# A change to a kernel

A Trainium2 kernel in raw Bass. Each change is traced through the code before it is run; then its result is given, and at the end why.

## The inputs

The reference program's inputs, by name, type and shape:

~~~text
x: float32 [32, 64, 256]
ctx_2048: float32 [32, 64, 256]
g_xattn: float32 [1]
g_ffn: float32 [1]
L0_xattn_gamma: float32 []
L0_ffn_router_weight: float32 [16, 256]
L0_ffn_router_bias: float32 [16]
L0_ffn_gate_up_proj: float32 [16, 256, 512]
L0_ffn_gate_up_proj_bias: float32 [16, 512]
L0_ffn_down_proj: float32 [16, 256, 256]
L0_ffn_down_proj_bias: float32 [16, 256]
~~~

## The kernel

This version passes the check below. Parts that the changes do not touch are left out, as marked.

~~~python
from contextlib import ExitStack
import concourse.bass as bass
from concourse import mybir
F32 = mybir.dt.float32
BF16 = mybir.dt.bfloat16
U32 = mybir.dt.uint32
I32 = mybir.dt.int32
ALU = mybir.AluOpType
ACT = mybir.ActivationFunctionType
AX = mybir.AxisListType
IndexOnAxis = bass.IndirectOffsetOnAxis
P = 128
EPS = 1e-5
ALPHA = 1.702
LIMIT = 7.0
HEADS = 8
TOPK = 4
MROW = 96
MB_PARTS = 3
def flamingo_gated_kernel(nc, x, ctx_in, g_xattn, g_ffn, gamma, router_w, router_b,
                          gate_up, gate_up_b, down, down_b, out):
    NB, CH, L = x.shape
    DH = CH // HEADS
    E, H, F2 = gate_up.shape
    D = F2 // 2
    TOK = NB * CH
    NT = TOK // P
    PAIRS = 2 * HEADS
    HC = H // P
    SCALE = float(DH) ** -0.5
    NPROD = 6
    STK = NPROD * DH
    REGION = P + TOK
    ROWS = E * REGION + P
    YSLOTS = 12
    PW = H + E
    MT = (TOK * TOPK - E) // P + E
    MWORDS = (MT + 5) // 4
    SKIP = 2 * TOK * TOPK
# ... lines 40 to 43 left out
    stacks = nc.dram_tensor("stacks", [NT, 2 * NPROD, P, L], BF16, kind="Internal").ap()
    att_raw = nc.dram_tensor("att_raw", [NB * 2, P, L], F32, kind="Internal").ap()
    rden_dram = nc.dram_tensor("rden_dram", [NB * HEADS, L], F32, kind="Internal").ap()
    xd = nc.dram_tensor("xd", [ROWS, PW], F32, kind="Internal").ap()
    yd = nc.dram_tensor("yd", [TOPK * TOK, H], F32, kind="Internal").ap()
    with ExitStack() as stack:
        def sb(name, shape, dt):
            return stack.enter_context(nc.sbuf_tensor(name, shape, dt))
        def sem(name):
            return stack.enter_context(nc.semaphore(name))
        bank = [stack.enter_context(nc.psum_tensor(f"bank{i}", [P, 512], F32)) for i in range(8)]
        S1, ST = bank[0:2], bank[2:4]
        PV, MVB, HB, RB = bank[4:8]
        GU, XTB, ATB, YB = bank[0:2], bank[2], bank[3], bank[4:6]
        wgu = sb("wgu", [P, E, HC, F2], F32)
        wdn = sb("wdn", [P, E, HC, H], F32)
        xs = sb("xs", [P, NT, L], F32)
# ... lines 61 to 70 left out
        qf = work[:, 5632:5888]
# ... lines 72 to 76 left out
        ysb = work[:, o:o + 4 * H].rearrange("p (s f) -> p s f", s=4)
        o += 4 * H
        xT = work[:, o:o + 2 * H].rearrange("p (s f) -> p s f", s=2)
        o += 2 * H
        actT = work[:, o:o + 2 * D].rearrange("p (s f) -> p s f", s=2)
        o += 2 * D
        gub = work[:, o:o + 2 * F2].rearrange("p (s f two) -> p s f two", s=2, two=2)
        o += 2 * F2
        glu = work[:, o:o + 2 * D].rearrange("p (s f) -> p s f", s=2)
        o += 2 * D
        act = work[:, o:o + 2 * D].rearrange("p (s f) -> p s f", s=2)
        assert o + 2 * D <= 7680
        yk = area[:].rearrange("p (s k f) -> p s k f", s=YSLOTS, k=TOPK)
        st1 = sb("st1", [P, 6], F32)
        mv1 = sb("mv1", [P, 2, 2], F32)
        rs1 = sb("rs1", [P, 2, 2], F32)
        st2 = sb("st2", [P, 6], F32)
        mv2 = sb("mv2", [P, 2, 2], F32)
        rs2 = sb("rs2", [P, 2, 2], F32)
        mx = sb("mx", [P, 2, PAIRS], F32)
        mrem = sb("mrem", [P, 2, PAIRS], F32)
        mpart = sb("mpart", [P, 2, MB_PARTS, PAIRS], BF16)
        mT = sb("mT", [MB_PARTS * PAIRS, 2, P], BF16)
        nat = sb("nat", [P, 2, L], F32)
        den = sb("den", [P, 2, 32], F32)
        rden = sb("rden", [P, 2, 32], F32)
        rdb = sb("rdb", [P, L], F32)
        pay = sb("pay", [P, 2, PW], F32)
        hT = sb("hT", [P, HC, P], F32)
        zpay = sb("zpay", [P, PW], F32)
        wr = sb("wr", [P, HC, E], F32)
        wr_nat = sb("wr_nat", [E, H], F32)
        br = sb("br", [P, E], F32)
        lg = sb("lg", [P, E], F32)
# ... lines 111 to 124 left out
        minus_half = sb("minus_half", [P, 1], F32)
        ident = sb("ident", [P, P], F32)
        identb = sb("identb", [P, P], BF16)
        before = sb("before", [P, P], BF16)
# ... lines 129 to 137 left out
        cnt, tiles_of, ends, begins, base, started, done, held = (sb(n, [P, E], F32) for n in
            ("cnt", "tiles_of", "ends", "begins", "base", "started", "done", "held"))
        cnti = sb("cnti", [P, 2, E], I32)
        sums = work[:, 4096:4096 + E * E].rearrange("p (a e) -> p a e", a=E)
        ntab = sb("ntab", [P, 4], F32)
        etab = sb("etab", [1, 4 * MWORDS + 2], F32)
        word = sb("word", [1, MWORDS], F32)
        tab_row = sb("tab_row", [1, MT], I32)
        tab_word = sb("tab_word", [1, MWORDS], I32)
        idxc = sb("idxc", [P, 4], U32)
        names = """passed x_in small_in w_in bias_in consts gates_ready wr_T wr_ready
            stats1 var1 var2 rstd1 q_ready k1_ready q1_ready kr_ready rem_ready k2_ready q2_ready split_ready stats1_link
            scores scores_T max_ready exp_ready pv_ready mpart_ready mpart_link m_T m_T_copied
            v_T v_T_copied o_copied rden_ready x1_ready x1_link stats2 stats2_link rstd2 h_ready h_T
            h_T_copied logits route_link route1 ranks route2 scattered counts table_link tile_rows_ready tile_rows_T table_ready stacks_set half_set zpay_set late_link late_consts
            x_T x_T_copied gu_ready act_T act_T_copied y_ready y_copied biased gate_ready sig_ready act_link
            act_ready dest_ready wts_link wts_ready exp_w fin_ready rd_out zero_in x_in_next x_in_late setup_link sum_link pow_link""".split()
        S = {n: sem(n) for n in names}
        parts_out = [sem(f"parts_out{i}") for i in range(2)]
        stk_in = [sem(f"stk_in{i}") for i in range(4)]
        mrow_in = [sem(f"mrow_in{i}") for i in range(4)]
        cs_in = [sem(f"cs_in{i}") for i in range(2)]
        cv_in = [sem(f"cv_in{i}") for i in range(2)]
        o_out = sem("o_out")
        nat_in = [sem(f"nat_in{i}") for i in range(2)]
        rdb_in = sem("rdb_in")
        sc_out = [sem(f"sc_out{i}") for i in range(2)]
        xt_in = [sem(f"xt_in{i}") for i in range(4)]
        y_out = [sem(f"y_out{i}") for i in range(4)]
        yk_in = [sem(f"yk_in{i}") for i in range(YSLOTS)]
        fin_out = sem("fin_out")
        class Step:
            def __init__(self, half, odd):
                self.half, self.odd, self.loop = half, odd, not isinstance(half, int)
            def on(self, lag):
                return self.loop or 0 <= 2 * self.half + self.odd - lag < NT
            def tile(self, lag):
                a, odd = divmod(self.odd - lag, 2)
                return 2 * self.half + 2 * a + odd, self.half + a, odd
            def least(self, v, small):
                return self.loop or v >= small
        LAST = NT + 5
        def steps(eng, body):
            for t in range(-2, 6):
                body(Step(t // 2, t % 2))
            with eng.Fori(3, 7) as half:
                body(Step(half, 0))
                body(Step(half, 1))
            for t in range(14, LAST):
                body(Step(t // 2, t % 2))
        def wait(eng, step, s, v):
            if step.least(v, 1):
                eng.wait_ge(s, v)
        def settle(eng):
            eng.sem_inc(S["passed"], 1)
        def chain(eng, s, per, u):
            count = [0]
            def link(ins):
                count[0] += 1
                assert count[0] <= per
                ins.then_inc(s, 1)
                eng.wait_ge(s, u * per + count[0])
            return link
        def chunk_loop(eng, body):
            for i in range(-1, 4):
                body(i // 4, i % 4)
            last = (MT - 1) // 4
            with eng.Fori(1, last) as quarter:
                for r in range(4):
                    body(quarter, r)
            for i in range(4 * last, MT + 2):
                body(i // 4, i % 4)
        def etile(quarter, r, lag):
            a, slot = divmod(r - lag, 4)
            i = 4 * quarter + 4 * a + slot
            return i, quarter + a, slot, (not isinstance(i, int)) or 0 <= i < MT
        def tile_rows(rows, u):
            return rows[bass.ds(P * u, P)].rearrange("(a d) l -> d a l", d=DH)
        def experts_of(eng, quarter):
            held_word = eng.value_load(tab_word[0:1, bass.ds(quarter, 1)], min_val=0, max_val=2 ** 24 - 1)
            return lambda k: (held_word >> (4 * (k + 2))) & (E - 1)
        block = stack.enter_context(nc.Block())
        @block.sync
        def _(sp):
            sp.dma_start(xs[:, 0], tile_rows(x_rows, 0)).then_inc(S["x_in"], 16)
            sp.dma_start(cs[:, 0], tile_rows(ctx_rows, 0)).then_inc(cs_in[0], 16)
            sp.dma_start(xs[:, 1], tile_rows(x_rows, 1)).then_inc(S["x_in"], 16)
            for t in (2, 3):
                sp.dma_start(xs[:, t], tile_rows(x_rows, t)).then_inc(S["x_in_next"], 16)
            sp.dma_start(gates[:, 0:1], g_xattn.rearrange("(a b) -> a b", a=1).to_broadcast([P, 1])).then_inc(S["small_in"], 16)
            sp.dma_start(gates[:, 1:2], g_ffn.rearrange("(a b) -> a b", a=1).to_broadcast([P, 1])).then_inc(S["small_in"], 16)
# ... lines 229 to 231 left out
            def stack_read(s, u, uh, r, b):
                sp.wait_ge(parts_out[r], 48 * (uh + 1))
                settle(sp)
                wait(sp, s, S["scores_T"], PAIRS * (u - 2) + HEADS * (b + 1))
                settle(sp)
                src = stacks[bass.ds(u, 1)].rearrange("o (two i) (d a) l -> (o i d) two a l", two=2, a=PAIRS)
                slot = 2 * r + b
                sp.dma_start(stk[0:STK, slot], src[:, :, HEADS * b:HEADS * (b + 1)]).then_inc(stk_in[slot], 16)
            def bias_load(to, rows, four):
                some = slice(4 * four, 4 * four + 4)
                sp.dma_start(to[:, some], rows[some].unsqueeze(0).to_broadcast([P, 4, rows.shape[1]])).then_inc(S["bias_in"], 16)
            def slot_bias(slot):
                sp.wait_ge(S["scores_T"], HEADS * (2 * NT - 3 + slot))
                bias_load(bias_gu, gate_up_b, slot)
            def body(s):
                t = None if s.loop else 2 * s.half + s.odd
                if s.on(3):
                    u, uh, r = s.tile(3)
# ... lines 250 to 253 left out
                if s.on(0):
                    stack_read(s, *s.tile(0), 1)
                if t == 0:
                    for v in range(4, NT):
                        sp.dma_start(xs[:, v], tile_rows(x_rows, v)).then_inc(S["x_in_late"], 16)
                if s.on(-2) and (s.loop or t > -2):
                    u, uh, r = s.tile(-2)
# ... lines 261 to 265 left out
                if s.on(-1):
                    u, uh, r = s.tile(-1)
# ... lines 268 to 278 left out
                if s.on(3):
                    u, uh, r = s.tile(3)
# ... lines 281 to 286 left out
                if s.on(2):
                    u, uh, r = s.tile(2)
# ... lines 289 to 293 left out
                    sp.dma_start(den[:, r], src[DH].rearrange("a (s i) -> a s i", s=8)).then_inc(nat_in[r], 16)
                    wait(sp, s, S["x1_ready"], u - 1)
                    settle(sp)
                    sp.dma_start(nat[:, r], src[0:DH]).then_inc(nat_in[r], 16)
                if t == NT + 2:
                    slot_bias(3)
                if s.on(-1):
                    if t == -1:
                        sp.wait_ge(S["stacks_set"], 2)
                    stack_read(s, *s.tile(-1), 0)
                if t == NT:
                    bias_load(bias_dn, down_b, 0)
                if s.on(0):
                    expert = s.tile(0)[0]
# ... lines 308 to 313 left out
                if t in range(4):
                    sp.wait_ge(S["zpay_set"], 1)
                    to = xd[4 * t * REGION:4 * (t + 1) * REGION].rearrange("(e r) f -> r e f", e=4)
                    sp.dma_start(to[0:P], zpay[:].unsqueeze(1).to_broadcast([P, 4, PW])).then_inc(S["zero_in"], 16)
                if t == 4:
                    sp.dma_start(xd[E * REGION:ROWS], zpay[:]).then_inc(S["zero_in"], 16)
                if t == NT - 2:
                    bias_load(bias_dn, down_b, 1)
# ... lines 322 to 327 left out
            sp.wait_ge(S["tile_rows_ready"], 1)
            sp.wait_ge(S["zero_in"], 16 * (E // 4 + 1))
            for r in range(2):
                sp.wait_ge(sc_out[r], 16 * TOPK * NT // 2)
            def expert_loads(quarter, r):
                i, iq, slot, on = etile(quarter, r, -1)
                if on:
                    if not isinstance(iq, int) or iq >= 1:
                        sp.wait_ge(S["x_T"], i - 3)
                        sp.wait_ge(S["dest_ready"], i - 3)
                    row = sp.value_load(tab_row[0:1, bass.ds(i, 1)], min_val=0, max_val=ROWS - P)
                    sp.dma_start(xt[:, slot], xd[bass.ds(row, P)]).then_inc(xt_in[slot], 16)
# ... lines 340 to 345 left out
            for u in range(NT):
                sp.wait_ge(S["fin_ready"], u + 1)
                if u + YSLOTS < NT:
                    sp.dma_start(yk[:, u], yv[u + YSLOTS]).then_inc(yk_in[u], 16)
                sp.dma_start(tile_rows(out_rows, u), xs[:, u]).then_inc(fin_out, 16)
            sp.wait_ge(fin_out, 16 * NT)
        @block.gpsimd
        def _(pool):
            nc.gpsimd.memset(minus_half[:], -0.5).then_inc(S["half_set"], 1)
            pool.wait_ge(S["half_set"], 1)
            nc.gpsimd.memset(stk[:, :, 0].bitcast(F32), 0.0).then_inc(S["stacks_set"], 1)
            nc.gpsimd.memset(zpay[:, 0:H], 0.0)
            nc.gpsimd.memset(zpay[:, H:PW].bitcast(U32), SKIP).then_inc(S["zpay_set"], 1)
            def constants():
# ... lines 360 to 369 left out
                nc.gpsimd.iota(iota_i[:, 0], pattern=[[0, TOPK], [1, E]], base=0, channel_multiplier=0)
                nc.gpsimd.iota(iota_i[:, 1], pattern=[[TOK, TOPK], [0, E]], base=0, channel_multiplier=0)
                nc.gpsimd.iota(iota_i[:, 2], pattern=[[0, TOPK], [REGION, E]], base=P, channel_multiplier=0)
                link(nc.gpsimd.iota(tok_i[:], pattern=[[P, NT]], base=0, channel_multiplier=1))
                nc.gpsimd.tensor_copy(iota_f[:], iota_i[:])
                link(nc.gpsimd.tensor_copy(tok_f[:], tok_i[:]))
                nc.gpsimd.tensor_copy(tok_f[:], tok_f[:]).then_inc(S["consts"], 1)
                pool.wait_ge(S["consts"], 1)
                nc.gpsimd.memset(etab[:], 0.0)
                nc.gpsimd.memset(upto[:], 1.0)
                nc.gpsimd.tensor_scalar(minus_row[:], tok_f[:, 0:1], float(-P), float(-P), ALU.mult, ALU.add)
                nc.gpsimd.tensor_copy(tile_no[:], tok_f[:, 0:1]).then_inc(S["late_link"], 1)
                pool.wait_ge(S["late_link"], 1)
                nc.gpsimd.affine_select(out=upto[:], in_=upto[:], compare_op=ALU.is_ge, fill=0.0, base=0,
                                        pattern=[[1, E], [-1, E]], channel_multiplier=0).then_inc(S["late_consts"], 1)
            def rstd(rs, u, r, got, done):
                pool.wait_ge(got, u + 1)
                settle(pool)
                nc.gpsimd.tensor_tensor(rs[:, r, 1:2], rs[:, r, 0:1], minus_half[:], ALU.pow).then_inc(done, 1)
            def max_parts(s, b):
                n = 2 * s.tile(0)[0] + b
                b = b % 2
                pool.wait_ge(S["max_ready"], HEADS * (n + 1))
                link = chain(pool, S["mpart_link"], 3, n)
                wait(pool, s, S["m_T"], n - 1)
                settle(pool)
                link(nc.gpsimd.tensor_copy(mpart[:, b, 0], mx[:, b]))
                link(nc.gpsimd.tensor_tensor(mrem[:, b], mx[:, b], mpart[:, b, 0], ALU.subtract))
                settle(pool)
                link(nc.gpsimd.tensor_copy(mpart[:, b, 1], mrem[:, b]))
                nc.gpsimd.tensor_tensor(mpart[:, b, 2], mrem[:, b], mpart[:, b, 1], ALU.subtract).then_inc(S["mpart_ready"], 1)
            def scatter_rows(s, choices):
                u, uh, r = s.tile(5)
                pool.wait_ge(S["route2"], u + 1)
                settle(pool)
                for k in choices:
                    nc.gpsimd.indirect_dma_start(out=xd, out_offset=IndexOnAxis(slots[:, r, k:k + 1], 0),
                                                 in_=pay[:, r], in_offset=None).then_inc(sc_out[r], 16)
            def body(s):
                t = None if s.loop else 2 * s.half + s.odd
                tail = not s.loop and t > NT
                if t == -1:
                    constants()
                if s.on(1):
                    max_parts(s, -1)
                if s.on(4):
                    u, uh, r = s.tile(4)
                    rstd(rs2, u, r, S["var2"], S["rstd2"])
                if s.on(5):
                    scatter_rows(s, range(TOPK) if tail else (0,))
                if s.on(-2):
                    u, uh, r = s.tile(-2)
                    pool.wait_ge(S["k1_ready"], u + 1)
                    nc.gpsimd.tensor_tensor(kr[:], cs[:, r], parts[:, r, K1], ALU.subtract).then_inc(S["kr_ready"], 1)
                    rstd(rs1, u, r, S["var1"], S["rstd1"])
                if s.on(0):
                    max_parts(s, 0)
                if s.on(3):
                    u, uh, r = s.tile(3)
                    pool.wait_ge(nat_in[r], 32 * (uh + 1))
                    pool.wait_ge(rdb_in, 16 * (u + 1))
                    link = chain(pool, S["x1_link"], 1, u)
                    link(nc.gpsimd.tensor_tensor(nat[:, r], nat[:, r], rdb[:], ALU.mult))
                    nc.gpsimd.tensor_tensor(xs[:, u], xs[:, u], nat[:, r], ALU.add).then_inc(S["x1_ready"], 1)
                if s.on(-2):
                    u, uh, r = s.tile(-2)
                    pool.wait_ge(S["q1_ready"], u + 1)
                    nc.gpsimd.tensor_tensor(qf[:], qf[:], parts[:, r, Q1], ALU.subtract).then_inc(S["rem_ready"], 1)
                if s.on(5) and not tail:
                    scatter_rows(s, (1,))
                if s.on(-2):
                    u, uh, r = s.tile(-2)
                    pool.wait_ge(S["k2_ready"], u + 1)
                    nc.gpsimd.tensor_tensor(parts[:, r, K3], kr[:], parts[:, r, K2], ALU.subtract)
                    pool.wait_ge(S["q2_ready"], u + 1)
                    nc.gpsimd.tensor_tensor(parts[:, r, Q3], qf[:], parts[:, r, Q2], ALU.subtract).then_inc(S["split_ready"], 1)
                if s.on(5) and not tail:
                    scatter_rows(s, (2, 3))
            steps(pool, body)
            def scatter(quarter, r):
                i, iq, slot, on = etile(quarter, r, 2)
                if on:
                    pool.wait_ge(S["y_copied"], i + 1)
                    settle(pool)
                    nc.gpsimd.indirect_dma_start(out=yd, out_offset=IndexOnAxis(idxc[:, slot:slot + 1], 0),
                                                 in_=ysb[:, slot], in_offset=None, bounds_check=TOPK * TOK - 1,
                                                 oob_is_err=False).then_inc(y_out[slot], 16)
            chunk_loop(pool, scatter)
        @block.scalar
        def _(act_e):
            def body(s):
# ... lines 461 to 466 left out
                for b in range(2):
                    for j in range(HEADS):
                        if s.on(1):
                            u = s.tile(1)[0]
                            n = PAIRS * u + HEADS * b + j
                            act_e.wait_ge(S["scores_T"], n + 1)
                            wait(act_e, s, S["pv_ready"], 2 * (2 * u + b - 1) + j // 4 + 1)
                            nc.scalar.activation(prob[:, j], ST[j % 2][:], ACT.Exp, scale=SCALE).then_inc(S["exp_ready"], 1)
                        at = HEADS * b + j
                        if s.on(-2):
                            u, uh, r = s.tile(-2)
                            if at == 5:
                                act_e.wait_ge(cs_in[r], 16 * (uh + 1))
                                wait(act_e, s, parts_out[r], 48 * uh)
                                wait(act_e, s, S["split_ready"], u)
                                nc.scalar.copy(parts[:, r, K1], cs[:, r]).then_inc(S["k1_ready"], 1)
                            if at == 10:
                                act_e.wait_ge(S["q_ready"], u + 1)
                                nc.scalar.copy(parts[:, r, Q1], qf[:]).then_inc(S["q1_ready"], 1)
                            if at == 9:
                                act_e.wait_ge(S["kr_ready"], u + 1)
                                nc.scalar.copy(parts[:, r, K2], kr[:]).then_inc(S["k2_ready"], 1)
                            if at == 13:
                                act_e.wait_ge(S["rem_ready"], u + 1)
                                nc.scalar.copy(parts[:, r, Q2], qf[:]).then_inc(S["q2_ready"], 1)
                        if at == 8 and s.on(0):
                            t, th, r = s.tile(0)
                            act_e.wait_ge(S["v_T"], t + 1)
                            wait(act_e, s, S["pv_ready"], 4 * (t - 1))
                            nc.scalar.copy(vt[:, r, :, :, 0:DH],
                                           HB[:, 0:2 * P].rearrange("p (c j v) -> p c j v", c=2, j=PAIRS)).then_inc(S["v_T_copied"], 1)
                        if j == 3 and (s.on(0) if b else s.on(1)):
                            n = 2 * s.tile(0)[0] + b - 1
                            rm = (b - 1) % 2
                            slot = (2 * s.odd + b - 1) % 4
                            act_e.wait_ge(S["m_T"], n + 1)
                            wait(act_e, s, mrow_in[(slot - 2) % 4], 16 * ((s.half if 2 * s.odd + b - 1 >= 0 else s.half - 1) + (1 if slot >= 2 else 0)))
                            nc.scalar.copy(mT[:, rm], MVB[0:MB_PARTS * PAIRS, 0:P // 2].bitcast(BF16)).then_inc(S["m_T_copied"], 1)
                        if j == 3 and (s.on(1) if b else s.on(2)):
                            n = 2 * s.tile(0)[0] + b - 3
                            act_e.wait_ge(S["pv_ready"], 2 * (n + 1))
                            wait(act_e, s, o_out, 16 * n)
                            nc.scalar.copy(osb[:], PV[:]).then_inc(S["o_copied"], 1)
                        if j == 4:
                            if s.on(0) if b else s.on(1):
                                n = 2 * s.tile(0)[0] + b - 1
# ... lines 513 to 515 left out
                            if s.on(1) if b else s.on(2):
                                n = 2 * s.tile(0)[0] + b - 3
# ... lines 518 to 520 left out
                        if at == 7 and s.on(4):
                            u = s.tile(4)[0]
                            act_e.wait_ge(S["h_T"], u + 1)
                            wait(act_e, s, S["logits"], u)
                            nc.scalar.copy(hT[:], HB[:, 2 * P:4 * P].rearrange("p (c q) -> p c q", c=HC)).then_inc(S["h_T_copied"], 1)
            steps(act_e, body)
            act_e.wait_ge(S["wts_link"], 1)
            nc.scalar.activation(wts[:], wts[:], ACT.Exp).then_inc(S["exp_w"], 1)
            def expert_act(quarter, r):
                i, iq, slot, on = etile(quarter, r, -1)
# ... lines 531 to 536 left out
                if on:
                    act_e.wait_ge(S["gate_ready"], i + 1)
                    if not isinstance(i, int) or i >= 2:
                        act_e.wait_ge(S["act_ready"], i - 1)
                    nc.scalar.activation(glu[:, slot % 2], gub[:, slot % 2, :, 0], ACT.Sigmoid, scale=ALPHA).then_inc(S["sig_ready"], 1)
                i, iq, slot, on = etile(quarter, r, 1)
                if on:
# ... lines 544 to 549 left out
        def _(dve):
            nc.vector.memset(PV[:], 0.0)
            def route(s, at):
                u, uh, r = s.tile(4)
                if s.on(4):
                    done = 10 * u
                    if at == 10:
                        dve.wait_ge(S["logits"], u + 1)
                        nc.vector.tensor_tensor(lg[:], RB[:, 0:E], br[:], ALU.add).then_inc(S["route_link"], 1)
                    if at == 11:
                        dve.wait_ge(S["route_link"], done + 1)
                        settle(dve)
                        nc.vector.max(best[:], lg[:]).then_inc(S["route_link"], 1)
                    if at == 12:
                        dve.wait_ge(S["route_link"], done + 2)
                        nc.vector.tensor_copy(top[:, bass.ds(u, 1)], best[:].unsqueeze(1))
                        nc.vector.max_index(tidx[:], best[:], lg[:]).then_inc(S["route_link"], 1)
                        dve.wait_ge(S["route_link"], done + 3)
                        nc.vector.tensor_copy(tidf[:], tidx[:, 0:TOPK]).then_inc(S["route_link"], 1)
                    if at == 13:
                        dve.wait_ge(S["route_link"], done + 4)
                        nc.vector.tensor_tensor(hot[:], e_iota, tidf[:].unsqueeze(2).to_broadcast([P, TOPK, E]),
                                                ALU.is_equal).then_inc(S["route_link"], 1)
                    if at == 14:
                        dve.wait_ge(S["route_link"], done + 5)
                        with nc.allow_low_precision("counts up to 16"):
                            nc.vector.tensor_reduce(pick[:, r], hot[:].rearrange("p k e -> p e k"), AX.X, ALU.add).then_inc(S["route_link"], 1)
                        nc.vector.tensor_tensor(tmp[:], hot[:], k_base, ALU.mult).then_inc(S["route_link"], 1)
                    if at == 15:
                        dve.wait_ge(S["route_link"], done + 7)
                        nc.vector.tensor_tensor(seen[:, 1 - r], seen[:, r], pick[:, r], ALU.add).then_inc(S["route1"], 1)
                        nc.vector.tensor_reduce(dst[:], tmp[:].rearrange("p k e -> p e k"), AX.X, ALU.add).then_inc(S["route_link"], 1)
                u, uh, r = s.tile(5)
                if s.on(5):
                    done = 10 * u + 8
                    if at == 0:
                        dve.wait_ge(S["route_link"], done)
                        settle(dve)
                        nc.vector.tensor_scalar(pay[:, r, H:PW].bitcast(U32), dst[:], tok_f[:, bass.ds(u, 1)], None, ALU.add)
                    if at == 2:
                        dve.wait_ge(S["ranks"], u + 1)
                        nc.vector.tensor_tensor(slot_base[:], RB[:, E:2 * E], e_region, ALU.add).then_inc(S["route_link"], 1)
                    if at == 3:
                        dve.wait_ge(S["route_link"], done + 1)
                        nc.vector.tensor_tensor(tmp[:], hot[:], slot_base[:].unsqueeze(1).to_broadcast([P, TOPK, E]),
                                                ALU.mult).then_inc(S["route_link"], 1)
                    if at == 4:
                        dve.wait_ge(S["route_link"], done + 2)
                        with nc.allow_low_precision("whole numbers under 2 ** 24"):
                            nc.vector.tensor_reduce(slots[:, r], tmp[:], AX.X, ALU.add).then_inc(S["route2"], 1)
            def body(s):
                if not s.loop and 2 * s.half + s.odd == -1:
                    nc.vector.memset(stk[:, :, 1].bitcast(U32), 0xBF80BF80).then_inc(S["stacks_set"], 1)
                if not s.loop and 2 * s.half + s.odd == 1:
                    dve.wait_ge(S["consts"], 1)
                    dve.wait_ge(S["gates_ready"], 1)
                    nc.vector.tensor_tensor(gates[:, 2:3], gates[:, 0:1], gates[:, 2:3], ALU.mult).then_inc(S["gates_ready"], 1)
                    dve.wait_ge(S["gates_ready"], 2)
                for at in range(PAIRS):
                    b, j = divmod(at, HEADS)
                    if s.on(0):
                        t = s.tile(0)[0]
                        dve.wait_ge(S["scores"], PAIRS * t + at + 1)
                        if j == 0:
                            wait(dve, s, S["mpart_ready"], 2 * t + b - 1)
                        nc.vector.tensor_reduce(mx[:, b, 2 * j:2 * j + 2], S1[j % 2][:].rearrange("p (c l) -> p c l", c=2),
                                                AX.X, ALU.max).then_inc(S["max_ready"], 1)
                    if s.on(4) and at == 0:
                        u, uh, r = s.tile(4)
                        dve.wait_ge(S["x1_ready"], u + 1)
                        nc.vector.bn_stats(st2[:], xs[:, u]).then_inc(S["stats2_link"], 1)
                    if s.on(4) and at == 1:
                        u, uh, r = s.tile(4)
                        dve.wait_ge(S["stats2_link"], u + 1)
                        settle(dve)
                        nc.vector.bn_aggr(mv2[:, r], st2[:]).then_inc(S["stats2"], 1)
                    if s.on(-2) and at == 5:
                        u, uh, r = s.tile(-2)
                        if s.loop or u >= 4:
                            dve.wait_ge(S["x_in_late"], 16 * (NT - 4))
                        elif u >= 2:
                            dve.wait_ge(S["x_in_next"], 32)
                        else:
                            dve.wait_ge(S["x_in"], 32)
                        nc.vector.bn_stats(st1[:], xs[:, u]).then_inc(S["stats1_link"], 1)
                    if s.on(-2) and at == 6:
                        u, uh, r = s.tile(-2)
                        dve.wait_ge(S["stats1_link"], u + 1)
                        settle(dve)
                        nc.vector.bn_aggr(mv1[:, r], st1[:]).then_inc(S["stats1"], 1)
                    if s.on(4) and at == 2:
                        u, uh, r = s.tile(4)
                        dve.wait_ge(S["stats2"], u + 1)
                        nc.vector.tensor_scalar(rs2[:, r, 0:1], mv2[:, r, 1:2], EPS, None, ALU.add).then_inc(S["var2"], 1)
                    if s.on(-2) and at == 7:
                        u, uh, r = s.tile(-2)
                        dve.wait_ge(S["stats1"], u + 1)
                        nc.vector.tensor_scalar(rs1[:, r, 0:1], mv1[:, r, 1:2], EPS, None, ALU.add).then_inc(S["var1"], 1)
                    if s.on(4) and at == 4:
                        u, uh, r = s.tile(4)
                        dve.wait_ge(S["rstd2"], u + 1)
                        wait(dve, s, sc_out[r], 16 * TOPK * uh)
                        nc.vector.tensor_scalar(pay[:, r, 0:H], xs[:, u], mv2[:, r, 0:1], rs2[:, r, 1:2],
                                                ALU.subtract, ALU.mult).then_inc(S["h_ready"], 1)
                    if s.on(-2) and at == 9:
                        u, uh, r = s.tile(-2)
                        dve.wait_ge(S["rstd1"], u + 1)
                        wait(dve, s, S["split_ready"], u)
                        nc.vector.tensor_scalar(qf[:], xs[:, u], mv1[:, r, 0:1], rs1[:, r, 1:2],
                                                ALU.subtract, ALU.mult).then_inc(S["q_ready"], 1)
                    if s.on(2) and at == 13:
                        u, uh, r = s.tile(2)
                        dve.wait_ge(nat_in[r], 32 * (uh + 1))
                        wait(dve, s, S["rd_out"], 16 * (u - 1))
                        nc.vector.reciprocal(rden[:, r], den[:, r]).then_inc(S["pow_link"], 1)
                    if s.on(2) and at == 14:
                        u, uh, r = s.tile(2)
                        dve.wait_ge(S["pow_link"], u + 1)
                        nc.vector.tensor_scalar(rden[:, r], rden[:, r], gates[:, 2:3], None, ALU.mult).then_inc(S["rden_ready"], 1)
                    route(s, at)
            steps(dve, body)
            link = chain(dve, S["table_link"], 21, 0)
            dve.wait_ge(S["counts"], 1)
            dve.wait_ge(S["late_consts"], 1)
            link(nc.vector.tensor_copy(cnt[:], RB[:, 0:E]))
# ... lines 675 to 694 left out
            def tile_of_word(k):
                return etab[:, k:k + 4 * (MWORDS - 1) + 1:4]
            link(nc.vector.scalar_tensor_tensor(word[:], tile_of_word(5), 16.0, tile_of_word(4), ALU.mult, ALU.add))
            for k in (3, 2, 1):
                link(nc.vector.scalar_tensor_tensor(word[:], word[:], 16.0, tile_of_word(k), ALU.mult, ALU.add))
            nc.vector.scalar_tensor_tensor(tab_word[:], word[:], 16.0, tile_of_word(0), ALU.mult, ALU.add).then_inc(S["table_ready"], 1)
            wlink = chain(dve, S["wts_link"], 4, 0)
            wlink(nc.vector.tensor_tensor(wts[:], top[:, :, 0:TOPK], top[:, :, 0:1].to_broadcast([P, NT, TOPK]), ALU.subtract))
            dve.wait_ge(S["exp_w"], 1)
            wlink(nc.vector.tensor_reduce(wsum[:], wts[:], AX.X, ALU.add))
            wlink(nc.vector.reciprocal(wsum[:], wsum[:]))
            wlink(nc.vector.tensor_scalar(wsum[:], wsum[:], gates[:, 1:2], None, ALU.mult))
            nc.vector.tensor_tensor(wts[:], wts[:], wsum[:].unsqueeze(2).to_broadcast([P, NT, TOPK]), ALU.mult).then_inc(S["wts_ready"], 1)
            dve.wait_ge(S["table_ready"], 1)
            dve.wait_ge(S["bias_in"], 128)
            turn = {}
            def expert_dve(quarter, r):
# ... lines 712 to 715 left out
                if on:
                    e = turn["expert"](r)
                    dve.wait_ge(xt_in[slot], 16 * (iq + 1))
                    if not isinstance(i, int) or i >= 4:
                        dve.wait_ge(y_out[slot], 16 * iq)
                    nc.vector.tensor_copy(idxc[:, slot:slot + 1], xt[:, slot, bass.ds(e + H, 1)].bitcast(U32)).then_inc(S["dest_ready"], 1)
                    dve.wait_ge(S["gu_ready"], i + 1)
                    link = chain(dve, S["act_link"], 2, i)
# ... lines 724 to 734 left out
                if on:
                    dve.wait_ge(S["sig_ready"], i + 1)
                    link(nc.vector.tensor_tensor(glu[:, slot % 2], gate, glu[:, slot % 2], ALU.mult))
                    if not isinstance(i, int) or i >= 2:
                        dve.wait_ge(S["act_T"], i - 1)
                    nc.vector.scalar_tensor_tensor(act[:, slot % 2], up, 1.0, glu[:, slot % 2], ALU.add, ALU.mult).then_inc(S["act_ready"], 1)
            chunk_loop(dve, expert_dve)
            for u in range(0, NT, 2):
                for k in range(TOPK):
                    for v in (u, u + 1):
                        if k == 0:
                            dve.wait_ge(yk_in[v % YSLOTS], 16 * (v // YSLOTS + 1))
                        else:
                            dve.wait_ge(S["sum_link"], 3 * u + 2 * (k - 1) + (v - u) + 1)
                        ins = nc.vector.scalar_tensor_tensor(xs[:, v], yk[:, v % YSLOTS, k], wts[:, v, k:k + 1],
                                                             xs[:, v], ALU.mult, ALU.add)
                        ins.then_inc(S["sum_link"] if k < TOPK - 1 else S["fin_ready"], 1)
        @block.tensor
        def _(pe):
# ... lines 754 to 759 left out
            def value_product(s, n, lag, b, quad, c):
                u, uh, r = s.tile(lag)
                if c == 0:
                    pe.wait_ge(S["exp_ready"], HEADS * n + 4 * quad + 4)
                    if quad == 0:
                        wait(pe, s, S["o_copied"], n)
                        pe.wait_ge(S["v_T_copied"], u + 1)
                for jj in range(4):
# ... lines 768 to 773 left out
            def body(s):
                t = s.tile(0)[0]
                for at in range(PAIRS):
                    b, j = divmod(at, HEADS)
                    if s.on(1):
                        u, uh, r = s.tile(1)
                        slot = 2 * r + b
                        n = PAIRS * u + at
                        if j == 0:
                            pe.wait_ge(mrow_in[slot], 16 * (uh + 1))
                        wait(pe, s, S["exp_ready"], n - 1)
                        for c in range(2):
                            ins = nc.tensor.matmul(ST[j % 2][:, c * L:(c + 1) * L],
# ... lines 787 to 789 left out
                    if s.on(0):
                        t, th, r = s.tile(0)
                        slot = 2 * r + b
                        if j == 0:
                            pe.wait_ge(stk_in[slot], 16 * (th + 1))
                        wait(pe, s, S["max_ready"], PAIRS * t + at - 1)
                        for c in range(2):
                            ins = nc.tensor.matmul(S1[j % 2][:, c * L:(c + 1) * L],
# ... lines 798 to 800 left out
                    if at == 0 and s.on(5):
                        u, uh, r = s.tile(5)
                        pe.wait_ge(S["route1"], u + 1)
                        nc.tensor.matmul(RB[:, E:2 * E], before[:], pick[:, r], start=True, stop=False)
                        nc.tensor.matmul(RB[:, E:2 * E], ones[:], seen[:, r], start=False, stop=True).then_inc(S["ranks"], 1)
                    if at == 4 and s.on(0):
                        t, th, r = s.tile(0)
                        pe.wait_ge(cv_in[r], 16 * (th + 1))
                        wait(pe, s, S["v_T_copied"], t)
                        for c in range(2):
                            ins = nc.tensor.transpose(HB[:, c * P:(c + 1) * P], cv[:, r, c * P:(c + 1) * P], ident[:])
                        ins.then_inc(S["v_T"], 1)
                    if j == 3 and (s.on(0) if b else s.on(1)):
                        n = 2 * t + b - 1
                        pe.wait_ge(S["mpart_ready"], n + 1)
                        wait(pe, s, S["m_T_copied"], n)
                        settle(pe)
                        nc.tensor.transpose(MVB[0:MB_PARTS * PAIRS, 0:P // 2].bitcast(BF16),
                                            mpart[:, (b - 1) % 2].rearrange("p s j -> p (s j)"),
                                            identb[:]).then_inc(S["m_T"], 1)
                    if at == 6 and s.on(4):
                        u, uh, r = s.tile(4)
                        pe.wait_ge(S["h_ready"], u + 1)
                        wait(pe, s, S["h_T_copied"], u)
                        for c in range(HC):
                            ins = nc.tensor.transpose(HB[:, (2 + c) * P:(3 + c) * P], pay[:, r, c * P:(c + 1) * P], ident[:])
                        ins.then_inc(S["h_T"], 1)
                    if at == 9 and s.on(4):
                        u = s.tile(4)[0]
                        pe.wait_ge(S["h_T_copied"], u + 1)
                        wait(pe, s, S["route1"], u)
                        for c in range(HC):
                            ins = nc.tensor.matmul(RB[:, 0:E], hT[:, c], wr[:, c], start=(c == 0), stop=(c == HC - 1))
                        ins.then_inc(S["logits"], 1)
                    if j in (1, 2):
                        lag = 1 if b else 2
                        if s.on(lag):
                            value_product(s, 2 * t + b - 3, lag, (b - 3) % 2, 1, j - 1)
                    if j in (5, 6) and s.on(1):
                        value_product(s, 2 * t + b - 2, 1, b, 0, j - 5)
            steps(pe, body)
            pe.wait_ge(S["route2"], NT)
            nc.tensor.matmul(RB[:, 0:E], ones[:], seen[:, NT % 2], start=True, stop=True).then_inc(S["counts"], 1)
            pe.wait_ge(S["tile_rows_T"], 1)
            nc.tensor.transpose(MVB[0:1, 0:MT], ntab[0:MT, 2:3], ident[0:MT, 0:MT])
            nc.tensor.transpose(MVB[0:1, P:P + MT], ntab[0:MT, 3:4], ident[0:MT, 0:MT]).then_inc(S["tile_rows_T"], 1)
            pe.wait_ge(S["table_ready"], 1)
            pe.wait_ge(S["w_in"], 32 * E)
            turn = {}
            def expert_pe(quarter, r):
# ... lines 851 to 881 left out
                if on:
                    pe.wait_ge(S["act_ready"], i + 1)
                    if not isinstance(i, int) or i >= 1:
                        pe.wait_ge(S["act_T_copied"], i)
# ... lines 886 to 889 left out
_INS = ["x", "ctx_2048", "g_xattn", "g_ffn", "L0_xattn_gamma", "L0_ffn_router_weight", "L0_ffn_router_bias",
        "L0_ffn_gate_up_proj", "L0_ffn_gate_up_proj_bias", "L0_ffn_down_proj", "L0_ffn_down_proj_bias"]
def kernel(**inputs):
# ... lines 893 to 897 left out
    for name in _INS:
# ... lines 899 to 902 left out
        args.append(nc.dram_tensor(f"in_{name}", a.shape, mybir.dt.from_np(a.dtype), kind="ExternalInput").ap())
    out = nc.dram_tensor("out_x", inputs["x"].shape, F32, kind="ExternalOutput").ap()
# ... lines 905 to 908 left out
~~~

## The check

Each version is built for the chip and then run in the instruction-level simulator with its race detector on. The run must end, and the outputs must be finite and agree with the reference within bounds. A version can fail by a data race, a semaphore race, a deadlock, NaN or inf, wrong values, a read of memory that it has not written, or a refusal by the build. The simulator fills memory that was never written with NaN and refuses most reads of bytes that still belong to an earlier tile.

## Change 1, to the kernel above

~~~diff
--- before.py
+++ after.py
@@ -89,10 +89,10 @@
         yk = area[:].rearrange("p (s k f) -> p s k f", s=YSLOTS, k=TOPK)
         st1 = sb("st1", [P, 6], F32)
         mv1 = sb("mv1", [P, 2, 2], F32)
-        rs1 = sb("rs1", [P, 2, 2], F32)
+        rs1 = sb("rs1", [P, 2, 3], F32)
         st2 = sb("st2", [P, 6], F32)
         mv2 = sb("mv2", [P, 2, 2], F32)
-        rs2 = sb("rs2", [P, 2, 2], F32)
+        rs2 = sb("rs2", [P, 2, 3], F32)
         mx = sb("mx", [P, 2, PAIRS], F32)
         mrem = sb("mrem", [P, 2, PAIRS], F32)
         mpart = sb("mpart", [P, 2, MB_PARTS, PAIRS], BF16)
@@ -151,7 +151,7 @@
             v_T v_T_copied o_copied rden_ready x1_ready x1_link stats2 stats2_link rstd2 h_ready h_T
             h_T_copied logits route_link route1 ranks route2 scattered counts table_link tile_rows_ready tile_rows_T table_ready stacks_set half_set zpay_set late_link late_consts
             x_T x_T_copied gu_ready act_T act_T_copied y_ready y_copied biased gate_ready sig_ready act_link
-            act_ready dest_ready wts_link wts_ready exp_w fin_ready rd_out zero_in x_in_next x_in_late setup_link sum_link pow_link""".split()
+            act_ready dest_ready wts_link wts_ready exp_w fin_ready rd_out zero_in x_in_next x_in_late setup_link sum_link pow_link rstd1_link rstd2_link""".split()
         S = {n: sem(n) for n in names}
         parts_out = [sem(f"parts_out{i}") for i in range(2)]
         stk_in = [sem(f"stk_in{i}") for i in range(4)]
@@ -382,10 +382,13 @@
                 pool.wait_ge(S["late_link"], 1)
                 nc.gpsimd.affine_select(out=upto[:], in_=upto[:], compare_op=ALU.is_ge, fill=0.0, base=0,
                                         pattern=[[1, E], [-1, E]], channel_multiplier=0).then_inc(S["late_consts"], 1)
-            def rstd(rs, u, r, got, done):
+            def rstd(rs, mv, u, r, got, link, done):
                 pool.wait_ge(got, u + 1)
                 settle(pool)
-                nc.gpsimd.tensor_tensor(rs[:, r, 1:2], rs[:, r, 0:1], minus_half[:], ALU.pow).then_inc(done, 1)
+                nc.gpsimd.tensor_tensor(rs[:, r, 1:2], rs[:, r, 0:1], minus_half[:], ALU.pow).then_inc(link, 1)
+                pool.wait_ge(link, u + 1)
+                settle(pool)
+                nc.gpsimd.tensor_scalar(rs[:, r, 2:3], mv[:, r, 0:1], rs[:, r, 1:2], -1.0, ALU.mult, ALU.mult).then_inc(done, 1)
             def max_parts(s, b):
                 n = 2 * s.tile(0)[0] + b
                 b = b % 2
@@ -414,14 +417,14 @@
                     max_parts(s, -1)
                 if s.on(4):
                     u, uh, r = s.tile(4)
-                    rstd(rs2, u, r, S["var2"], S["rstd2"])
+                    rstd(rs2, mv2, u, r, S["var2"], S["rstd2_link"], S["rstd2"])
                 if s.on(5):
                     scatter_rows(s, range(TOPK) if tail else (0,))
                 if s.on(-2):
                     u, uh, r = s.tile(-2)
                     pool.wait_ge(S["k1_ready"], u + 1)
                     nc.gpsimd.tensor_tensor(kr[:], cs[:, r], parts[:, r, K1], ALU.subtract).then_inc(S["kr_ready"], 1)
-                    rstd(rs1, u, r, S["var1"], S["rstd1"])
+                    rstd(rs1, mv1, u, r, S["var1"], S["rstd1_link"], S["rstd1"])
                 if s.on(0):
                     max_parts(s, 0)
                 if s.on(3):
@@ -480,6 +483,11 @@
                                 wait(act_e, s, parts_out[r], 48 * uh)
                                 wait(act_e, s, S["split_ready"], u)
                                 nc.scalar.copy(parts[:, r, K1], cs[:, r]).then_inc(S["k1_ready"], 1)
+                            if at == 9:
+                                act_e.wait_ge(S["rstd1"], u + 1)
+                                wait(act_e, s, S["split_ready"], u)
+                                nc.scalar.activation(qf[:], xs[:, u], ACT.Identity, scale=rs1[:, r, 1:2],
+                                                     bias=rs1[:, r, 2:3]).then_inc(S["q_ready"], 1)
                             if at == 10:
                                 act_e.wait_ge(S["q_ready"], u + 1)
                                 nc.scalar.copy(parts[:, r, Q1], qf[:]).then_inc(S["q1_ready"], 1)
@@ -489,6 +497,12 @@
                             if at == 13:
                                 act_e.wait_ge(S["rem_ready"], u + 1)
                                 nc.scalar.copy(parts[:, r, Q2], qf[:]).then_inc(S["q2_ready"], 1)
+                        if at == 4 and s.on(4):
+                            u, uh, r = s.tile(4)
+                            act_e.wait_ge(S["rstd2"], u + 1)
+                            wait(act_e, s, sc_out[r], 16 * TOPK * uh)
+                            nc.scalar.activation(pay[:, r, 0:H], xs[:, u], ACT.Identity, scale=rs2[:, r, 1:2],
+                                                 bias=rs2[:, r, 2:3]).then_inc(S["h_ready"], 1)
                         if at == 8 and s.on(0):
                             t, th, r = s.tile(0)
                             act_e.wait_ge(S["v_T"], t + 1)
@@ -645,18 +659,6 @@
                         u, uh, r = s.tile(-2)
                         dve.wait_ge(S["stats1"], u + 1)
                         nc.vector.tensor_scalar(rs1[:, r, 0:1], mv1[:, r, 1:2], EPS, None, ALU.add).then_inc(S["var1"], 1)
-                    if s.on(4) and at == 4:
-                        u, uh, r = s.tile(4)
-                        dve.wait_ge(S["rstd2"], u + 1)
-                        wait(dve, s, sc_out[r], 16 * TOPK * uh)
-                        nc.vector.tensor_scalar(pay[:, r, 0:H], xs[:, u], mv2[:, r, 0:1], rs2[:, r, 1:2],
-                                                ALU.subtract, ALU.mult).then_inc(S["h_ready"], 1)
-                    if s.on(-2) and at == 9:
-                        u, uh, r = s.tile(-2)
-                        dve.wait_ge(S["rstd1"], u + 1)
-                        wait(dve, s, S["split_ready"], u)
-                        nc.vector.tensor_scalar(qf[:], xs[:, u], mv1[:, r, 0:1], rs1[:, r, 1:2],
-                                                ALU.subtract, ALU.mult).then_inc(S["q_ready"], 1)
                     if s.on(2) and at == 13:
                         u, uh, r = s.tile(2)
                         dve.wait_ge(nat_in[r], 32 * (uh + 1))
~~~

### Trace

1. The diff in order.
 - `rs1` and `rs2` grow from [P, 2, 2] to [P, 2, 3], which is 8 bytes per partition each.
 - Two semaphores are added, `rstd1_link` and `rstd2_link`.
 - `rstd` gets `mv` and `link`; a second GpSimd instruction writes `rs[:, r, 2:3]` from `mv[:, r, 0:1]` and `rs[:, r, 1:2]`.
 - The two calls pass `mv2`/`rstd2_link` and `mv1`/`rstd1_link`.
 - ScalarE at `at == 9` writes `qf` from `xs[:, u]` and `rs1`, and raises `q_ready`.
 - ScalarE at `at == 4` writes `pay[:, r, 0:H]` from `xs[:, u]` and `rs2`, and raises `h_ready`.
 - VectorE loses both normalisations with their waits: `rstd2`, `sc_out[r]`, `rstd1`, `split_ready`.

2. Arithmetic. The old form is (x − mean)·rstd. The new third column is mean·rstd·(−1), and the activation gives func(scale·in + bias) = x·rstd − mean·rstd, with `ACT.Identity` as func. The Trainium skill page on ScalarE states that affine as one fused multiply-add in fp32, with [128,1] pointer operands allowed for scale and bias. `qf`, `pay`, `xs` and `rs*` are fp32 in SBUF as far as the printed lines show. The rounding changes by about one fp32 step; only a router near-tie could notice it.

3. New Pool pair. The pow does `.then_inc(link, 1)`, then `pool.wait_ge(link, u + 1)`, then the multiply reads column 1. For u=0 the wait is 1, for u=7 it is 8, for u=NT−1 it is NT; each link semaphore gets one increment per tile from one instruction. Same-core partitions are used and the wait is present anyway. Is `mv[:, r, 0:1]` written by then? `bn_aggr` raises `stats1`, VectorE waits on `stats1` and writes `rs1[:, r, 0:1]` with `var1`, and Pool waits on `var1`. The mean is therefore there.

4. Does VectorE now overwrite `mv1[:, r]` or `rs1[:, r, 0:1]` while Pool or ScalarE still reads tile u? The removed `rstd1` wait used to guard this. The next writer of slot r is tile u+2, at step t=u, `at == 6` and `at == 7`. At that step VectorE has already done `dve.wait_ge(S["scores"], PAIRS * t + at + 1)` with t=u. Scores of tile u need `stk_in`, which needs `parts_out` of tile u, whose Q parts come from `qf` of tile u, after ScalarE read `rs1`. For u=2, step 0 waits on scores of tile 0; tiles 0 and 1, at steps −2 and −1, have no earlier reader; tile 9 at step 7 waits on scores of tile 7. The issue of the `parts_out` DMAs is in left-out lines, but the stack cannot hold tile u's split without it. Pool's writes of columns 1 and 2 for u+2 follow `var1`, so they inherit the order.

5. The same for `mv2`/`rs2`. Tile u is handled at step u+4; slot r is rewritten at step u+6, `at == 1`. In step u+4, `at == 10`, VectorE waits `logits >= u + 1`. That follows `h_T_copied`, `h_T`, `h_ready`, ScalarE's activation and `rstd2`. The removed wait is replaced by this chain, on the first trip (u=0, step 4) and the last (u=NT−1, step NT+3) alike.

6. Removed `sc_out[r]` wait. VectorE still writes `pay[:, r, H:PW]` at step u+5 `at == 0` and `slots[:, r]` at `at == 4`, both read by the scatter DMAs of tile u−2. ScalarE now waits `16 * TOPK * uh` before its `pay` write: u=2 gives 64, u=3 gives 64, u=4 gives 128. VectorE reaches these writes only after `logits >= u + 1`, which lies behind that ScalarE wait. Can tile u's own scatters raise `sc_out[r]` early and fill the count? They issue after `route2 >= u + 1`, which is behind the same chain. The increments cannot mix.

7. `pay[:, r, 0:H]` has another reader, the PE transposes of tile u−2. ScalarE waited `h_T` for that tile at `at == 7` two steps before, so its new write is behind them.

8. `qf`. Tile u overwrites it after `wait(..., S["split_ready"], u)`, meaning Pool's subtraction for Q3 of tile u−1 has finished; ScalarE's own Q1 and Q2 copies of that tile lie before `split_ready`. `at == 10` waits `q_ready >= u + 1` on its own engine's write. The removed VectorE wait on `split_ready` protected only `qf` in the printed code.

9. `xs[:, u]` on ScalarE. For `qf`: the x loads precede `bn_stats` through VectorE's `x_in*` waits, then `var1`, `rstd1`. For `pay`: `x1_ready` precedes `bn_stats` of `st2`, then `var2`, `rstd2`. Pool's later write of `xs[:, u]` at step u+3 needs `nat_in` of tile u, behind its scores and so behind the `qf` read. The final VectorE sums follow `logits`. All ordered.

10. Is there a deadlock at ScalarE `at == 4`? It waits on `rstd2` of u=t−4. Pool order: `max_parts(-1)`, then `rstd2`, then scatter, then the `k1_ready` wait. `rstd2` needs `var2` from VectorE `at == 2`, hence scores through at=2 and, for t≥5, `ranks` from PE `at == 0`. PE up to at=2 needs the previous half's exps and exps up to at=0 of this step, which ScalarE has issued. PE at=3 needs `mpart_ready` from `max_parts(-1)`, which precedes `rstd2`. ScalarE's `k1_ready` comes at `at == 5`, after this wait, but Pool's `rstd2` precedes its own `k1_ready` wait. `sc_out` there counts tiles up to t−6, issued by Pool in step t−1. No cycle.

11. ScalarE `at == 9` waits on `rstd1`. Pool needs `kr` (`k1_ready`, already issued at 5), scatter 0 (`route2`, VectorE `at == 4`) and `var1` (VectorE `at == 7`). That needs PE through at=7; PE at 6 waits on `h_ready`, issued by ScalarE at 4; PE's exp waits there reach at=5. ScalarE at 7 waits `h_T`, produced at PE 6. `max_parts(0)` comes after `rstd1` on Pool and is first needed by PE at=11 and ScalarE at=11. The K2 copy at `at == 9` stands after the new block and needs only `kr_ready`, which Pool raises before `rstd1`. At t=−2 only tile 0 is active and the same order holds; in the tail Pool still calls `rstd2` before all scatters, up to t=NT+3. No cycle.

12. Build. The 85 names plus some forty other semaphores stay below the 256 on the core, of which some are reserved. The [P, 1] scalar and −1.0 on GpSimd touch SBUF only. `xs[:, u]` with a loop register is already indexed that way on VectorE and Pool. The left-out lines of ScalarE's `body` are unchanged and only issue later.

13. Weighing. No fault was met. The riskiest access is VectorE's rewrite of `mv1[:, r]` now that Pool also reads it and `rstd1` is no longer waited on; `dve.wait_ge(S["scores"], PAIRS * t + at + 1)` closes it, and the `logits` wait closes `mv2`, `pay` and `slots`. Remaining risk is a router near-tie or a builder rule not visible. The forecast is a pass.

Verdict before the run: it passes the check (chance of passing: 87 in 100).

### Result

The version failed with a data race.

~~~text
PsumBankConflict: PSUM bank conflict (core 0): PE WRITE(bank7) and the earlier DVE READ(bank7) both use PSUM bank 7, partitions 0-31, and nothing orders them: the earlier instruction is DVE instruction #540 and engine PE is only synchronized with DVE instructions through #539.
Prior Instruction I-3846 : DVE TensorTensor wait:S[ranks]>=12 out=[dt.float32@slot_base_set:[[16, 128], [1, 16]]] in=[dt.float32@bank7_set+16:[[512, 128], [1, 16]], dt.float32@iota_f_set+128:[[192, 128], [1, 16]]] op=AluOpType.add  update:S[route_link]++1
Current Instruction I-6423 :  PE Matmult wait:S[route1]>=12 out=[dt.float32@bank7_set:[[512, 128], [1, 16]]] in=[dt.float32@wr_set:[[32, 128], [1, 16]], dt.float32@hT_set:[[256, 128], [1, 128]]] start_tensor_calc=True stop_tensor_calc=False tile_size=(128, 128) tile_position=(0, 0) 
~~~

## Trying a fix

Bank 7 is `RB`. The earlier access is VectorE's `slot_base` read of `RB[:, E:2 * E]`: `ranks>=12` means tile 11, step 16, `at == 2`. The current one is PE's `RB[:, 0:E]` matmul: `route1>=12` means tile 12, the same step, `at == 9`. `route1` of tile 11 came in step 15, before that read. The old `h_ready` came from VectorE at `at == 4`, after the read, and PE waits for it at `at == 6`. The change moved `h_ready` to ScalarE. Up to step 15 the score matmuls' `max_ready` wait still orders the banks; step 16 is past `s.on(0)`, so nothing does. Steps 17 to 19 share the slip. PE must wait for VectorE past the read. `route2 >= u`, raised by the slot reduction at `at == 4`, supplies this; placed at the logits matmul, it leaves both ScalarE activations in place.

~~~diff
--- before.py
+++ after.py
@@ -832,4 +832,5 @@
                         pe.wait_ge(S["h_T_copied"], u + 1)
                         wait(pe, s, S["route1"], u)
+                        wait(pe, s, S["route2"], u)
                         for c in range(HC):
                             ins = nc.tensor.matmul(RB[:, 0:E], hT[:, c], wr[:, c], start=(c == 0), stop=(c == HC - 1))
~~~

For tile 12, `route2 >= 12` needs tile 11's slot reduction, which depends on the `slot_base` read through two `route_link` waits. For tile 0 the wait is skipped. VectorE reaches that reduction after `ranks` from PE at `at == 0` and, while scores run, those through `at == 4`, so no cycle arises. The next `route2` increment follows these logits, so the count is clean. A second lost ordering hidden by this failure remains the main risk. Chance of passing: 88 in 100.

The patched version passed the check.

The simulator run confirms that the added wait removes the reported conflict; the patched version was not run on a chip. It cures the fault and keeps the change whole. It orders slightly more than needed: the logits matmul also waits for the product into `tmp` and the reduction into `slots`. "step 16 is past `s.on(0)`" and "Steps 17 to 19" rest on `NT` being 16, which is not printed but follows: step 13 of the loop already handles tile 15 under `s.on(-2)`, and with a larger `NT` the `max_ready` wait would have ordered step 16.

## Why change 1 failed

The rule is that of the Trainium skill page on PSUM: accesses of two engines are kept apart by bank and quadrant, not by address. Disjoint columns of `RB` therefore still need an order.

Before the change, VectorE's `h_ready` gave PE that order in every step, because it stood behind the `slot_base` add on the same queue. The latest VectorE instruction that ScalarE's `h_ready` stands behind is `var2`, which comes before `route(s, at)` at `at == 2`.

On a chip, a TensorE write and a VectorE read meeting in one bank and quadrant raise `PSUM_COLLISION` and spoil the read, disjoint columns included, says the Trainium skill page on PSUM. Whether they meet in time is not run.

The trace in hindsight. The forecast was wrong. Step 10 is the false one: it held that `var2` needs "for t≥5, `ranks` from PE `at == 0`". The `ranks` wait sits in `route(s, at)`, called at the end of each `at`, after the `var2` instruction. So `var2` does not follow the `slot_base` read of that trip.

Steps 4 to 6 took up waits that VectorE lost and asked whether VectorE might run ahead. No step asked what the moved increment, `h_ready`, had told its waiter PE about other VectorE work. Listing VectorE's reads of `RB` before the old `at == 4` block would have shown `nc.vector.tensor_tensor(slot_base[:], RB[:, E:2 * E], e_region, ALU.add)`.

Running a step with `s.on(4)` true and `s.on(0)` false by hand would have exposed the gap. Step 5 named the last such step, NT+3, but only for `mv2` and `rs2`. The patched version orders those steps too, since its `route2` wait does not depend on `s.on(0)`.

To carry over. When an increment moves to another engine, list what the old engine did before it and check that each waiter is still ordered after those accesses that conflict with its later ones. In PSUM, judge conflicts by bank and quadrant rather than by column. Repeat this for the tail steps, where other waits such as `max_ready` drop out.
